# A change to a kernel

A Trainium2 kernel in raw Bass. Each change is traced through the code before it is run; then its result is given, and at the end why.

## The inputs

From the reference program:

~~~python
kernel_name = 'mk_gnn_preln_d2_gnn_r8_b52c8a'
~~~

The reference program's inputs, by name, type and shape:

~~~text
x: float32 [6250, 128]
src: int32 [106250]
dst: int32 [106250]
edge_attr_128: float32 [106250, 128]
edge_weight: float32 [106250]
L0_gnn_W_msg: float32 [384, 128]
L0_gnn_W_self: float32 [128, 128]
L1_gnn_W1_l: float32 [128, 128]
L1_gnn_b1_l: float32 [128]
L1_gnn_W1_r: float32 [128, 128]
L1_gnn_W2_l: float32 [128, 128]
L1_gnn_b2_l: float32 [128]
L1_gnn_W2_r: float32 [128, 128]
~~~

## The kernel

This version passes the check below. Parts that the changes do not touch are left out, as marked.

~~~python
from contextlib import ExitStack
import numpy as np
import concourse.bass as bass
from concourse import mybir
from concourse.alu_op_type import AluOpType as ALU
F32 = mybir.dt.float32
I32 = mybir.dt.int32
F32R = mybir.dt.float32r
BF16 = mybir.dt.bfloat16
U8 = mybir.dt.uint8
ACT = mybir.ActivationFunctionType
AX = mybir.AxisListType
N = 6250
E = 106250
D = 128
NB = 49
NP = NB * 128
NT = 831
EP = NT * 128
# ... lines 20 to 24 left out
NG = 70
EPS = 1e-5
ND = 3
NPR = 7
NCOV = 6
NU = 3
NK = 4
NDG = 2
NVS = 2
VB = 8
BG = 38
BM = 36
NPQ = 6
KW = BM // 4
NKW = 13 - KW
# ... lines 40 to 48 stand in the diff
SPACE = 3
WM = 1.5
MEND = 30
# ... lines 52 to 58 stand in the diff
    "give.act": -1, "block_mix.act": 3, "load_q.dve": 3, "block_mix.dve": 1,
    "count.pe": 1, "load_group.sp": 5, "load_group.dve": 1,
# ... lines 61 to 69 stand in the diff
NR = 2
def spread(n):
    f = min(max(n / N, 0.0), 1.0)
    return 6.0 * (2 * 50000 * f * (1 - f)) ** 0.5 + 60
def node_span(e0, e1):
    lo = 0
    while lo < N and 17 * (lo + 1) + spread(lo + 1) <= e0:
        lo += 1
    hi = lo
    while hi < NP and 17 * hi - spread(hi) <= e1:
        hi += 1
    return lo, hi
def cover_blocks():
    out = []
    for g in range(NG):
        lo, hi = node_span(1536 * g, min(1536 * g + 1535, EP - 1))
        hi = min(hi, PADN + 1)
        out.append((lo // 128, min((hi + 127) // 128, NB)))
# ... lines 88 to 97 left out
def constants():
# ... lines 99 to 109 left out
    for g, (a, b) in enumerate(cov):
# ... lines 111 to 120 left out
def layout(x, src, dst, ea, ew, wm, ws, w1l, b1, w1r, w2l, b2, w2r):
    pad = EP - E
    srcp = np.concatenate([src, np.zeros(pad, np.int32)])
    dstp = np.concatenate([dst, np.full(pad, PADN, np.int32)])
    ewp = np.concatenate([ew, np.zeros(pad, np.float32)])
# ... lines 126 to 149 left out
    return {
        "x": np.concatenate([x, np.zeros((NP - N, D), np.float32)]),
        "ea": np.concatenate([ea, np.zeros((pad, D), np.float32)]),
# ... lines 153 to 161 left out
        "wts": np.concatenate([ws, wm[0:D], wm[D:2 * D], wm[2 * D:], w1l.T, w1r.T, w2l.T, w2r.T], 1),
        "bia": np.ascontiguousarray(np.broadcast_to(np.concatenate([b1, b2])[None], (128, 2 * D))),
    }
def build(nc, A, out):
    ctx = ExitStack()
    def sb(name, shape, dt, where=ctx):
        return where.enter_context(nc.sbuf_tensor(name, shape, dt))
    def sem(name):
        return ctx.enter_context(nc.semaphore(name))
    def dram(name, shape, dt):
        return nc.dram_tensor(name, shape, dt, kind="Internal").ap()
    h_d = dram("h_d", (NP, D), F32)
    x1_d = dram("x1_d", (NP, D), F32)
    c_d = dram("c_d", (NB, 128, NB, 128), U8)
# ... lines 176 to 179 left out
    g1_d = dram("g1_d", (NP, D), F32)
    g2_d = dram("g2_d", (NP, D), F32)
    r1_d = dram("r1_d", (NP, D), F32)
    r2_d = dram("r2_d", (NP, D), F32)
    with ctx:
        ps = [ctx.enter_context(nc.psum_tensor(f"ps{i}", [128, 512], F32)) for i in range(4)]
        pc = ctx.enter_context(nc.psum_tensor("pc", [128, 4, 512], F32))
# ... lines 187 to 189 left out
        W = sb("W", [128, 8, D], F32)
        bia = sb("bia", [128, 2, D], F32)
# ... lines 192 to 213 left out
        OH = sb("OH", [128, 2, NCOV, 128], F32)
# ... lines 215 to 218 left out
        def scope(*shapes):
            with ExitStack() as part:
                return [sb(n, shape, dt, part) for n, shape, dt in shapes]
        hi, = scope(("hi", [128, NB, D], F32R))
        H = sb("H", [128, NB, D], F32)
        rows, rcm, win, wew, wdl, wky = scope(
            ("rows", [128, NWC, 128], I32), ("rcm", [128, NWC, 128], F32), ("win", [128, KW, 256], I32),
            ("wew", [128, NKW, 384], I32), ("wdl", [128, NWC, 128], F32), ("wky", [128, NWC, 128], F32))
        lo, Ut, sp7 = scope(("lo", [128, NB, D], F32R), ("Ut", [128, NU, 4, QG, 128], U8), ("sp7", [128, 2, 7, D], F32))
        Cb = sb("Cb", [128, 2, NB, 128], U8)
        Jt = sb("Jt", [128, NJ, 8, 196], BF16)
        Rt = sb("Rt", [128, NR, 16, 128], BF16)
        RW = sb("RW", [128, 2, 2, 8, 128], BF16)
        Sq = sb("Sq", [128, 2, 12, 32], F32)
# ... lines 233 to 241 stand in the diff
        sdt = sb("sdt", [128, 2], I32, slo)
        swt = sb("swt", [128, 1], F32, slo)
        sdf = sb("sdf", [128, 1], F32, slo)
        sR = sb("sR", [128, 258], F32, slo)
        sdg = sb("sdg", [128, 128], F32, slo)
        sel = sb("sel", [128, 128], F32, slo)
        stp = sb("stp", [128, 128], F32, slo)
        sfm = sb("sfm", [128, 4], F32, slo)
        sid = sb("sid", [128, 1], I32, slo)
        sO = sb("sO", [128, 258], F32, slo)
# ... lines 252 to 276 left out
        dix, wre, i196 = scope(("dix", [128, NIDX - NT], I32), ("wre", [128, NMW], F32), ("i196", [128, 196], BF16))
# ... lines 278 to 308 left out
        def common_sp(e):
# ... lines 310 to 316 left out
            e.dma_start(W[:, :, :], A["wts"].rearrange("p (k f) -> p k f", f=D)).then_inc(s_lw, 16)
            e.dma_start(bia[:, :, :], A["bia"].rearrange("p (k f) -> p k f", f=D)).then_inc(s_lw, 16)
# ... lines 319 to 321 left out
        def common_dve(e):
# ... lines 323 to 346 left out
            def stats(c):
                i = c % 2
                e.wait_ge(s_xc[c], 16)
                for b in range(7):
                    last = e.bn_stats(st[:, i, b, :], H[:, 7 * c + b, :])
                link(e, last)
                for b in range(7):
                    last = e.bn_aggr(mv[:, i, b, :], st[:, i, b, :])
                link(e, last)
# ... lines 356 to 384 left out
        def common_act(e):
# ... lines 386 to 388 left out
            def apply(c):
                e.wait_ge(s_rs, c + 1)
                for b in range(7):
                    last = e.activation(H[:, 7 * c + b, :], H[:, 7 * c + b, :], ACT.Relu,
                                        bias=nm[:, c % 2, b:b + 1], scale=rs[:, c % 2, b:b + 1])
                last.then_inc(s_ln, 1)
# ... lines 395 to 421 left out
        def turns():
# ... lines 423 to 428 left out
            def edge_steps(table, acc, width, first):
                def turn(e, t):
                    return e.dma_start(sdt[:, :], rows_of(rec2, t))
                def gather(e, t):
                    return e.indirect_dma_start(sR[:, 0:128], None, table, bass.IndirectOffsetOnAxis(sdt[:, 0:1], 0))
# ... lines 434 to 436 left out
                steps = [("sp", turn), ("pool", gather)]
# ... lines 438 to 508 left out
            last = sage(s2_d, g2_d, 6) + [
# ... lines 510 to 519 left out
            return [
# ... lines 521 to 528 left out
                loop(NB - 1, *last, store(out, sy[:, :])),
                once(*[(en, lambda e, b, f=f: f(e, NB - 1)) for en, f in last],
                     ("sp", lambda e, b: e.dma_start(out[128 * (NB - 1):N, :], sy[0:rest, :]))),
            ]
        def general(me):
            def run(e):
# ... lines 535 to 545 left out
                def body(g, n, steps, i):
                    for s, (who, f) in enumerate(steps):
                        if who == me:
# ... lines 549 to 552 left out
                            if who == "pool":
                                ins.then_inc(s_pd[g], 16)
                                own = sum(w == "pool" for w, _ in steps)
                                nth = sum(w == "pool" for w, _ in steps[:s + 1])
# ... lines 557 to 564 left out
                for g, (n, steps) in enumerate(groups):
                    if any(who == me for who, _ in steps):
# ... lines 567 to 580 left out
        def task(name, **parts):
            for who, part in parts.items():
                for i, f in enumerate(part if isinstance(part, list) else [part]):
                    tasks.append((nt[0] + lag.get(name + "." + who, 0) + i * lag.get(name, 0), who, f))
        def tick():
            nt[0] += 1
# ... lines 587 to 590 left out
        assert max(final[b] - first[b] + 1 for b in range(NB)) <= NCOV
        NGP = final[BM - 1] + 1
        GQ0 = first[BM]
        NGQ = NG - GQ0
# ... lines 595 to 603 left out
        s_one, s_sw, s_p1, s_pe, s_oh, s_p2, s_ab, s_tr, s_tb, s_li0, s_rd, s_x1, s_q2, s_r2 = [
            sem(n) for n in ("s_one", "s_sw", "s_p1", "s_pe", "s_oh", "s_p2", "s_ab", "s_tr", "s_tb", "s_li0", "s_rd",
                             "s_x1", "s_q2", "s_r2")]
        s_iv, s_tab, s_tt, s_te, s_cn, s_cr, s_jr, s_cm, s_ce, s_sq1, s_q1, s_qe, s_mm = [
            sem(n) for n in ("s_iv", "s_tab", "s_tt", "s_te", "s_cn", "s_cr", "s_jr", "s_cm", "s_ce", "s_sq1", "s_q1",
                             "s_qe", "s_mm")]
# ... lines 610 to 664 left out
        def flip_tables(i):
# ... lines 666 to 669 left out
            def pe(e):
# ... lines 671 to 673 left out
                for k in range(n):
                    last = e.transpose(ps[2][:, 128 * k:128 * k + 128], src[:, k0 + k, :], ident)
                last.then_inc(s_tt, 1)
# ... lines 677 to 682 left out
        def flip_weights():
            bank = hand(2, s_te, 9)
            def pe(e):
                bank(e)
                for k in range(NKW):
                    last = e.transpose(ps[2][:, 128 * k:128 * k + 128], wewr[:, k, :, 2].bitcast(F32), ident)
                last.then_inc(s_tt, 1)
            def dve(e):
                o = 32 * BM - 128 * KW
# ... lines 692 to 724 left out
        def load_group(g):
            s = g % ND
            def sp(e):
                if g >= ND:
                    e.wait_ge(s_p1, g - ND + 1)
                edge_rows(e, Dt[:, :, :, 128:256], s, g, s_ea)
            def pool(e):
# ... lines 732 to 734 left out
                if g >= ND:
                    e.wait_ge(s_p1, g - ND + 1)
# ... lines 737 to 740 left out
            def dve(e):
                if g >= ND:
                    e.wait_ge(s_p1, g - ND + 1)
                slot_weights(e, Sw, s, g).then_inc(s_sw, 1)
            task("load_group", sp=sp, pool=pool, dve=dve)
        def level1(g):
# ... lines 747 to 749 left out
            def pe(e):
# ... lines 751 to 756 left out
                for j in range(3):
                    for i in range(nw):
                        t = 3 * i + j
                        last = e.matmul(ps[0][32 * i:32 * i + 32, 0:257], Sw[:, s, t, :], Dt[:, s, t, :],
                                        start=(j == 0), stop=(j == 2), skip_group_check=True)
                last.then_inc(s_p1, 1)
            def act(e):
                e.wait_ge(s_p1, g + 1)
                gone = [b for b in range(BM) if first[b] <= g - NPR]
                if gone:
                    assert all(final[b] < g for b in gone)
                    e.wait_ge(s_p2, seq[gone[-1]] + 1)
                e.activation(Pt[0:32 * nw, g % NPR, :], ps[0][0:32 * nw, 0:257], ACT.Copy).then_inc(s_pe, 1)
            task("level1", pe=pe, act=act)
        def load_q(x):
            s = x % 2
            def sp(e):
                if x >= 2:
                    e.wait_ge(s_q1, x - 1)
                edge_rows(e, Dq[:, :, :, 0:128], s, GQ0 + x, s_eq)
            def dve(e):
                if x >= 2:
                    e.wait_ge(s_q1, x - 1)
                slot_weights(e, Sq, s, GQ0 + x).then_inc(s_sq1, 1)
            task("load_q", sp=sp, dve=dve)
        def level1_q(x):
# ... lines 783 to 786 left out
            def pe(e):
# ... lines 788 to 790 left out
                for j in range(3):
                    for i in range(nw):
                        t = 3 * i + j
                        last = e.matmul(ps[0][32 * i:32 * i + 32, 0:129], Sq[:, s, t, :], Dq[:, s, t, :],
                                        start=(j == 0), stop=(j == 2), skip_group_check=True)
                last.then_inc(s_q1, 1)
            def act(e):
                e.wait_ge(s_q1, x + 1)
                gone = [b for b in range(BM, NB) if first[b] <= g - NPQ]
                if gone:
                    assert all(final[b] < g for b in gone)
                    e.wait_ge(s_p2, seq[gone[-1]] + 1)
                e.activation(Pq[0:32 * nw, x % NPQ, :], ps[0][0:32 * nw, 0:129], ACT.Copy).then_inc(s_qe, 1)
            task("level1_q", pe=pe, act=act)
        seq = {}
        def block_sum(b):
            n = len(seq)
            seq[b] = n
            gs = range(first[b], final[b] + 1)
            bank = hand(1, s_ab, n + 1)
            width, off = (257, 0) if b < BM else (129, 128)
            def rows_in(g):
                return 32 * (group_tiles(g) // 3)
            def dve(e):
                if n >= 2:
                    e.wait_ge(s_p2, n - 1)
                for i, g in enumerate(gs):
                    r = rows_in(g)
                    last = e.tensor_scalar(OH[0:r, n % 2, i, :], iota[0:r, :], 128.0 * b, rowid[0:r, g:g + 1],
                                           ALU.add, ALU.is_equal)
                last.then_inc(s_oh, 1)
            def pe(e):
                e.wait_ge(s_oh, n + 1)
                if b < BM:
# ... lines 825 to 828 left out
                for i, g in enumerate(gs):
                    r = rows_in(g)
                    rhs = Pt[0:r, g % NPR, :] if b < BM else Pq[0:r, (g - GQ0) % NPQ, :]
                    last = e.matmul(ps[1][:, 0:width], OH[0:r, n % 2, i, :], rhs, start=(i == 0),
                                    stop=(i == len(gs) - 1))
                last.then_inc(s_p2, 1)
            def act(e):
                e.wait_ge(s_p2, n + 1)
# ... lines 837 to 844 left out
            task("block_sum", dve=dve, pe=pe, act=act, sp=sp)
        flipped = set()
        def block_flip(b):
            flipped.add(b)
            n = seq[b]
            bank = hand(1, s_tb, n + 1)
            if b >= BM:
                hand(2, s_tb, n + 1)
            def pe(e):
# ... lines 854 to 857 left out
                for o, t in enumerate((AB[:, n % 2, 0:128], AB[:, n % 2, 128:256], H[:, b, :])):
                    if o or b < BM:
                        last = e.transpose(ps[1][:, 128 * o:128 * o + 128], t, ident)
                last.then_inc(s_tr, 1)
            def act(e):
                if n >= 2:
                    e.wait_ge(s_li0, n - 1)
                if b >= BM:
                    e.wait_ge(s_mm, 7 * (b - BM + 1))
# ... lines 867 to 873 left out
        def block_mix(b):
            n = seq[b]
# ... lines 876 to 917 left out
            task("block_mix", pe=pe, dve=[product, add, moments, variance], sp=[sp], act=[act])
        def block_norm(b):
            n = seq[b]
# ... lines 921 to 947 left out
            task("block_norm", dve=[inverse, ratio, newton, refined, bias], act=[act])
        turn_of = {}
# ... lines 950 to 953 left out
        def give(L, b):
            m = len(turn_of)
            turn_of[L, b] = m
# ... lines 957 to 968 left out
            task("give", pe=pe, act=act)
        def give_r(L, b):
            m = turn_of[L, b]
# ... lines 972 to 986 left out
            task("give_r", pe=pe, dve=dve, sp=sp)
        plain_blocks = list(range(BG))
        order = []
        for i in range(NB - BM):
            take_ = plain_blocks[MEND * i // (NB - BM):MEND * (i + 1) // (NB - BM)]
            order += [(BM + i, True)] + [(b, False) for b in take_]
# ... lines 993 to 995 left out
        parts = [(i, v) for i in range(len(octs)) for v in range(2)]
# ... lines 997 to 1003 left out
        def hot(i):
            k, mine = octs[i]
            def dve(e):
# ... lines 1007 to 1014 left out
                if mine:
                    m = k - 4 * BM
                    if m >= 2:
                        e.wait_ge(s_cm, 2 * (octs.index((k - 2, True)) + 1))
# ... lines 1019 to 1022 left out
                    for part, to in ((1, RW[:, m % 2, 0, :, :]), (2, RW[:, m % 2, 1, :, :]), (0, own)):
                        e.tensor_tensor(pairs(to), pairs(own), each(wpp[:, part, 8 * (m % 4):8 * (m % 4) + 8, :], 64), ALU.mult)
# ... lines 1025 to 1029 left out
        def count(t):
            i, v = parts[t]
            k, mine = octs[i]
            b = k // 4
            m = k - 4 * BM
            n = None if mine else count_blocks.index(b)
            def pe(e):
# ... lines 1037 to 1039 left out
                for j in range(4):
                    w = 4 * v + j
                    dst = pc[:, 2 * (t % 2) + j // 2, 256 * (j % 2):256 * (j % 2) + 196]
                    J = Jt[:, i % NJ, w, :]
                    own = Rt[:, i // 2 % NR, w + 8 * (i % 2), :]
                    if mine:
                        e.matmul(dst, own, J, start=True, stop=False)
                        e.matmul(dst, RW[:, m % 2, 0, w, :], J, start=False, stop=False)
                        last = e.matmul(dst, RW[:, m % 2, 1, w, :], J, start=False, stop=True)
                    else:
                        last = e.matmul(dst, own, J, start=True, stop=True)
                last.then_inc(s_cm, 1)
            def act(e):
# ... lines 1053 to 1055 left out
                if mine and b > BM:
                    e.wait_ge(s_mm, 7 * (b - BM))
                o = 32 * (k % 4) + 16 * v
                dst = Mt[:, :, o:o + 16] if mine else Cb[:, n % 2, :, o:o + 16]
                src = pc[:, 2 * (t % 2):2 * (t % 2) + 2, :].rearrange("p x (w c) -> p (x w) c", c=256)[:, :, 0:196]
# ... lines 1061 to 1072 left out
        def weigh(b, j):
            bank = hand(2, s_iv, 1) if j == 0 else None
            def pe(e):
                if j == 0:
                    bank(e)
                    e.wait_ge(s_ce, 2 * (octs.index((4 * b + 3, True)) + 1))
                    if b == BM:
                        e.wait_ge(s_ln, 7)
                for q in range(7 * j, 7 * j + 7):
                    last = e.matmul(ps[2][:, 0:128], H[:, q, :], Mt[:, q, :], start=(q == 0), stop=(q == NB - 1))
                last.then_inc(s_mm, 1)
            task("weigh", pe=pe)
        stages = (block_sum, block_flip, block_mix, block_norm, lambda b: give(0, b), lambda b: give_r(0, b))
        s_u = [sem(f"s_u{i}") for i in range(NU)]
        s_s7 = [sem(f"s_s7{i}") for i in range(2)]
        s_gg = [sem(f"s_gg{i}") for i in range(NDG)]
        s_rl = [sem(f"s_rl{i}") for i in range(4)]
        s_xl = [sem(f"s_xl{i}") for i in range(4)]
        s_out = [sem(f"s_out{i}") for i in range(2)]
        s_ka, s_kv, s_dm, s_hl, s_hv, s_ge, s_ll, s_y, s_mx, s_ex, s_lg, s_v2, s_o = [
            sem(n) for n in ("s_ka", "s_kv", "s_dm", "s_hl", "s_hv", "s_ge", "s_ll", "s_y", "s_mx", "s_ex", "s_lg",
                             "s_v2", "s_o")]
        s_sg, s_g1, s_ge1, s_go2, s_g2, s_gv = [
            sem(n) for n in ("s_sg", "s_g1", "s_ge1", "s_go2", "s_g2", "s_gv")]
        NQG = NB // QG
        late_q = list(range((BM - 6) // 7, (BM - 1) // 7 + 1))
        QO = [[q for q in range(NQG) if q not in late_q] + late_q]
        last_q = sorted(set(b // 7 for b in range(BG - 4, BG)))
        QO.append([q for q in range(NQG) if q not in last_q] + last_q)
# ... lines 1102 to 1121 stand in the diff
                    all_counts(e)
                if i >= NU:
                    unit_done(e, 2 * (i - NU))
                    unit_done(e, 2 * (i - NU) + 1)
                e.dma_start(Ut[:, i % NU, 0:len(bs), :, :].rearrange("p b q d -> p b (q d)"),
                            c_d[bs[0]:bs[-1] + 1, :, QG * qg:QG * qg + QG, :].rearrange("b p q d -> p b (q d)"))\
                    .then_inc(s_u[i % NU], 16)
            task("load_counts", sp=sp)
        def cast(t):
            i = t // 2
            q0, q1 = HALF[t % 2]
# ... lines 1133 to 1139 stand in the diff
                dst = Kt[:, t % NK, 0:q1 - q0, 0:128 * n].rearrange("p q (b d) -> p q b d", d=128)
                src = Ut[:, i % NU, 0:n, q0:q1, :].rearrange("p b q d -> p q b d")
                if unit_by[t] == "dve":
                    e.tensor_copy(dst, src).then_inc(s_kv, 1)
                else:
                    e.activation(dst, src, ACT.Copy).then_inc(s_ka, 1)
            task("cast", **{unit_by[t]: go})
        def split_load(L, x):
            n = 7 * L + x
            j = QO[L][x]
            def sp(e):
                if n == 0:
                    all_counts(e)
                    e.wait_ge(s_q1, NGQ)
                stored(e, s_gs, [turn_of[L, b] for b in range(7 * j, 7 * j + 7)])
                if n >= 2:
                    e.wait_ge(s_hv, n - 1)
                e.dma_start(sp7[:, n % 2, :, :], blocks((g1_d, g2_d)[L])[:, 7 * j:7 * j + 7, :])\
                    .then_inc(s_s7[n % 2], 16)
            task("split_load", sp=sp)
        def split(L, x):
            n = 7 * L + x
            j = QO[L][x]
            sl = slice(7 * j, 7 * j + 7)
            def free(e):
                e.wait_ge(s_s7[n % 2], 16 * (n // 2 + 1))
                if L == 0:
# ... lines 1167 to 1173 stand in the diff
            def dve(e):
                free(e)
                e.wait_ge(s_hl, n + 1)
                e.tensor_tensor(lo[:, sl, :], sp7[:, n % 2, :, :], hi[:, sl, :].bitcast(F32), ALU.subtract)\
                    .then_inc(s_hv, 1)
# ... lines 1179 to 1185 stand in the diff
            n = 128 * len(chunk_of(i))
            def pe(e):
                unit_done(e, t)
                if c == 0:
                    e.wait_ge(s_hv, 7 * L + x + 1)
# ... lines 1191 to 1202 stand in the diff
            task("dense", pe=pe)
        ll_of_chunk = {}
# ... lines 1205 to 1214 stand in the diff
            n = group_tiles(g)
            z = L * NGG + x
            s = z % NDG
            T = [128, n, 32]
            def pool(e):
                if x == 0:
                    if L == 0:
                        e.wait_ge(s_p1, NGP)
                        e.wait_ge(s_p2, NB)
                    stored(e, s_gs, [turn_of[L, b] for b in range(NB)])
                if z >= NDG:
                    e.wait_ge(s_g1, z - NDG + 1)
                for t in range(n):
                    c = 12 * g + t
                    e.indirect_dma_start(Dg[:, s, t, :], None, (g1_d, g2_d)[L],
                                         bass.IndirectOffsetOnAxis(idx[:, c:c + 1], 0)).then_inc(s_gg[s], 16)
            def dve(e):
                if z == 0:
                    e.wait_ge(s_p1, NGP)
                    e.wait_ge(s_p2, NB)
                if z >= NDG:
                    e.wait_ge(s_g1, z - NDG + 1)
                e.tensor_tensor(Sg[:, s, 0:n, :], con[:, CI32:CI32 + 32].unsqueeze(1).broadcast_to(T),
                                drel[:, 12 * g:12 * g + n].unsqueeze(2).broadcast_to(T), ALU.is_equal)\
                    .then_inc(s_sg, 1)
            task("gather", pool=pool, dve=dve)
        gcount = {}
        tot = [0] * NDG
        for z in range(2 * NGG):
            tot[z % NDG] += 16 * group_tiles(groups[z % NGG])
            gcount[z] = tot[z % NDG]
        gsum_of = {}
        def gather1(L, x):
            g = groups[x]
            nw = group_tiles(g) // 3
            z = L * NGG + x
            s = z % NDG
            bank = hand(0, s_ge1, z + 1)
            def pe(e):
# ... lines 1254 to 1256 left out
                for j in range(3):
                    for i in range(nw):
                        last = e.matmul(ps[0][32 * i:32 * i + 32, 0:D], Sg[:, s, 3 * i + j, :], Dg[:, s, 3 * i + j, :],
                                        start=(j == 0), stop=(j == 2), skip_group_check=True)
                last.then_inc(s_g1, 1)
            def act(e):
                e.wait_ge(s_g1, z + 1)
                if x >= NPR:
                    gone = [b for b in range(BG, NB) if first[b] <= g - NPR]
                    assert all(final[b] < g for b in gone)
# ... lines 1267 to 1270 left out
                e.activation(Pg[0:32 * nw, x % NPR, :], ps[0][0:32 * nw, 0:D], ACT.Copy).then_inc(s_ge1, 1)
            task("gather1", pe=pe, act=act)
        gll = {}
        def gather_sum(L, b):
# ... lines 1275 to 1279 left out
            def dve(e):
                e.wait_ge(s_p2, NB)
                if y >= 2:
                    e.wait_ge(s_g2, y - 1)
                for i, g in enumerate(gs):
                    n = rows_in(g)
                    last = e.tensor_scalar(OH[0:n, y % 2, i, :], iota[0:n, :], 128.0 * b, rowid[0:n, g:g + 1],
                                           ALU.add, ALU.is_equal)
                last.then_inc(s_go2, 1)
            bank = hand(1, s_gv, y + 1)
            def pe(e):
                e.wait_ge(s_go2, y + 1)
                e.wait_ge(s_ge1, L * NGG + groups.index(final[b]) + 1)
                bank(e)
                for i, g in enumerate(gs):
                    n = rows_in(g)
                    last = e.matmul(ps[1][:, 0:D], Pg[0:n, groups.index(g) % NPR, :], OH[0:n, y % 2, i, :],
                                    start=(i == 0), stop=(i == len(gs) - 1))
                last.then_inc(s_g2, 1)
            def act(e):
# ... lines 1300 to 1302 left out
                e.activation(gT[:, y % 2, :], ps[1][:, 0:D], ACT.Copy).then_inc(s_gv, 1)
            task("gather_sum", dve=dve, pe=pe, act=act)
# ... lines 1305 to 1307 left out
        came = [[0, 0] for _ in range(4)]
        def load_terms(L, bs, kind):
            n = nload[kind]
            nload[kind] += 1
            slot = 2 * kind + n % 2
            came[slot][0] += 16
            came[slot][1] += 16 * L
            for o, b in enumerate(bs):
                terms[L, b] = (kind, n, slot, o, *came[slot])
            def sp(e):
                if n >= 2:
                    e.wait_ge(*freed[kind, n - 2])
                stored(e, s_rr, [turn_of[L, b] for b in bs])
                if n < 2 and L == 0:
                    e.wait_ge(s_p2, NB)
                    e.wait_ge(s_mm, 7 * (NB - BM))
                b0, b1 = 128 * bs[0], 128 * bs[-1] + 128
                e.dma_start(rl[:, slot, 0:len(bs), :], blocks((r1_d, r2_d)[L][b0:b1, :])).then_inc(s_rl[slot], 16)
                if L == 1:
                    e.dma_start(x2[:, slot, 0:len(bs), :], blocks(x1_d[b0:b1, :])).then_inc(s_xl[slot], 16)
            task("load_terms", sp=sp)
        nll = [0]
        vplan = []
        def apply_w(L, b):
            m = nll[0]
            nll[0] += 1
            mine = m - L * NB
            if b < BG:
                c = [b in bs for bs in chunks].index(True)
                k = L * NCK + c
                lhs = aT[:, k % 2, 128 * (b - chunks[c][0]):128 * (b - chunks[c][0]) + 128]
                if b == chunks[c][-1]:
                    ll_of_chunk[k] = m + 1
            else:
# ... lines 1342 to 1348 stand in the diff
            def pe(e):
                if b < BG:
                    e.wait_ge(s_ge, k + 1)
                else:
                    e.wait_ge(s_gv, y + 1)
                if m == 0:
                    e.wait_ge(s_ce, len(parts))
                if m >= 2:
                    e.wait_ge(s_y, m - 1)
                e.matmul(p, lhs, W[:, 4 + 2 * L, :], start=True, stop=True).then_inc(s_ll, 1)
            def dve(e):
# ... lines 1360 to 1368 left out
                ins = e.scalar_tensor_tensor(u, p, invc[:, b:b + 1], rl[:, slot, o, :], ALU.mult, ALU.add)
                if L == 0:
                    ins.then_inc(s_y, 1)
                else:
                    ins.then_inc(s_y, 1)
                    e.wait_ge(s_y, m + 1)
                    e.tensor_reduce(mxs[:, b:b + 1], u, AX.X, ALU.max, negate=True).then_inc(s_mx, 1)
                    e.wait_ge(s_xl[slot], count_x)
                    e.wait_ge(s_mx, mine + 1)
                    v, w = divmod(mine, VB)
                    if v >= NVS and w == 0:
                        e.wait_ge(s_out[v % NVS], 16 * vplan_dmas[v - NVS])
                    e.scalar_tensor_tensor(vs[:, v % NVS, w, :], u, mxs[:, b:b + 1], x2[:, slot, o, :],
                                           ALU.add, ALU.add).then_inc(s_v2, 1)
            def act(e):
# ... lines 1384 to 1388 left out
                else:
# ... lines 1390 to 1392 left out
                    e.activation(xe[:, mine % 2, :], u, ACT.Exp, bias=mxs[:, b:b + 1],
                                 accum_out=sms[:, mine:mine + 1]).then_inc(s_ex, 1)
            if L == 1:
                vplan.append(b)
            task("apply_w", pe=pe, dve=dve, act=act)
        vplan_dmas = {}
        def finish_log(v):
            m0, m1 = VB * v, min(VB * v + VB, NB)
            def act(e):
                e.wait_ge(s_ex, m1)
                e.activation(lns[:, m0:m1], sms[:, m0:m1], ACT.Ln).then_inc(s_lg, 1)
            task("finish_log", act=act)
        def finish(v):
# ... lines 1406 to 1408 left out
            for o, b in enumerate(bs):
                if runs and b == runs[-1][1] + runs[-1][2] and b != NB - 1:
                    runs[-1][2] += 1
                else:
                    runs.append([o, b, 1])
            vplan_dmas[v] = len(runs) + (vplan_dmas[v - NVS] if v >= NVS else 0)
            def dve(e):
                e.wait_ge(s_lg, v + 1)
                e.wait_ge(s_v2, m1)
                for m in range(m0, m1):
                    last = e.tensor_scalar(vs[:, v % NVS, m - m0, :], vs[:, v % NVS, m - m0, :], lns[:, m:m + 1], None,
                                           ALU.subtract)
                last.then_inc(s_o, 1)
            def sp(e):
                e.wait_ge(s_o, v + 1)
                for o, b, n in runs:
                    if b == NB - 1:
                        e.dma_start(out[128 * b:N, :], vs[0:N - 128 * b, v % NVS, o, :]).then_inc(s_out[v % NVS], 16)
                    else:
                        e.dma_start(blocks(out[128 * b:128 * (b + n), :]), vs[:, v % NVS, o:o + n, :])\
                            .then_inc(s_out[v % NVS], 16)
            task("finish", dve=dve, sp=sp)
        ncast = [0]
        def casts_to(n):
            while ncast[0] < min(n, 4 * NI):
                cast(ncast[0])
                ncast[0] += 1
# ... lines 1436 to 1441 stand in the diff
        nfin = [0]
        def step():
            tick()
            slot[0] += 1
            while follow and follow[0][0] <= slot[0]:
                follow.pop(0)[1]()
            if line:
                line.pop(0)()
        def later(n, f):
            follow.append((slot[0] + n, f))
            follow.sort(key=lambda item: item[0])
        def after_w(L, b):
            apply_w(L, b)
            if L == 0:
                later(1, lambda: give(1, b))
                later(2, lambda: give_r(1, b))
            elif len(vplan) % VB == 0 or len(vplan) == NB:
                v = nfin[0]
                nfin[0] += 1
                later(1, lambda: finish_log(v))
                later(3, lambda: finish(v))
        def take_group(L, x):
            gather1(L, x)
            if x + NDG < NGG:
                gather(L, x + NDG)
            for b in range(BG, NB):
                if final[b] == groups[x]:
                    line.append(lambda b=b: (gather_sum(L, b), load_terms(L, [b], 1)))
                    line.append(lambda b=b: after_w(L, b))
        task("take_group", dve=slots)
        task("take_group", dve=windows, sp=cnt_out)
# ... lines 1473 to 1477 left out
        flight = []
        ready = []
        done = [0, 0]
        def advance(gap):
            for f in flight:
                f[2] -= 1
                if f[2] <= 0:
                    stages[f[1]](f[0])
                    f[1] += 1
                    f[2] = min(gap, GAPS[f[1] - 1])
            flight[:] = [f for f in flight if f[1] < len(stages)]
            if ready and not any(f[1] < 3 for f in flight):
                b = ready.pop(0)
                block_sum(b)
                flight.append([b, 1, min(gap, GAPS[0])])
        extra = []
        nq = [0]
        def extra_for(b):
            while nq[0] <= final[b] - GQ0:
                x = nq[0]
                nq[0] += 1
                if x == 0:
                    extra.append(lambda: load_q(0))
                    extra.append(lambda: load_q(1))
                extra.append(lambda x=x: (level1_q(x), load_q(x + 2) if x + 2 < NGQ else None))
            for j in range(7):
                extra.append(lambda j=j: weigh(b, j))
            extra.append(lambda: ready.append(b))
        def more():
            if any(b >= BM and b not in flipped for b in list(seq) + ready):
                for _ in range(SPACE):
                    tick()
                advance(1)
            else:
                extra.pop(0)()
        weight = [WM if octs[i][1] else 1.0 for i, v in parts]
        weight = [sum(weight[:t + 1]) for t in range(len(parts))]
        for _ in range(8):
            tick()
        for g in range(NGP):
            for u in range(SUB):
                if u == 0:
                    level1(g)
                    if g + ND < NGP:
                        load_group(g + ND)
                    ready += [b for b in range(BM) if final[b] == g]
                if g == 1 and u == 1:
                    flip_counts()
                part = (g - G0 + (u + 1) / SUB) / (NGP - GE - G0)
                k = sum(x <= part * weight[-1] for x in weight) if part > 0 else 0
                while done[1] < k:
                    i = parts[done[1]][0]
                    mine = octs[i][1]
                    while done[0] < min(i + 1 + LEAD, len(octs)):
                        hot(done[0])
                        done[0] += 1
                    while extra and mine:
                        more()
                    count(done[1])
                    done[1] += 1
                    tick()
                    advance(99)
                    if done[1] % 8 == 0 and mine:
                        extra_for(octs[i][0] // 4)
# ... lines 1542 to 1606 stand in the diff
                step()
                step()
            if L == 0:
                while any((1, b) not in turn_of for q in QO[1][0:2] for b in range(7 * q, 7 * q + 7)):
                    step()
# ... lines 1612 to 1617 stand in the diff
            step()
        assert nll[0] == 2 * NB and nfin[0] == (NB + VB - 1) // VB
        def direct(me):
            def run(e):
                for _, who, part in sorted(tasks, key=lambda item: item[0]):
                    if who == me:
                        part(e)
                if me == "sp":
                    for v in (nfin[0] - 2, nfin[0] - 1):
                        e.wait_ge(s_out[v % NVS], 16 * vplan_dmas[v])
            return run
        with nc.Block() as block:
            @block.sync
            def _(e):
# ... lines 1632 to 1634 left out
            def _(e):
# ... lines 1636 to 1638 left out
            def _(e):
# ... lines 1640 to 1642 left out
            def _(e):
# ... lines 1644 to 1646 left out
            def _(e):
# ... lines 1648 to 1651 left out
def kernel(**inputs):
# ... lines 1653 to 1658 left out
    out = nc.dram_tensor("out", (N, D), F32, kind="ExternalOutput").ap()
# ... lines 1660 to 1662 left out
~~~

## The check

Each version is built for the chip and then run in the instruction-level simulator with its race detector on. The run must end, and the outputs must be finite and agree with the reference within bounds. A version can fail by a data race, a semaphore race, a deadlock, NaN or inf, wrong values, a read of memory that it has not written, or a refusal by the build. The simulator fills memory that was never written with NaN and refuses most reads of bytes that still belong to an earlier tile. The race detector takes semaphore waits and drains, with what follows from them, as order. Queue order serves between TensorE's matmuls and transposes, except in the row-tile case below; on another engine it does not order a compute instruction's write after an earlier compute instruction's read, whatever the distance. It also counts as data races, when nothing orders them, two engines on one PSUM bank and 32-partition quadrant, reads included; two matmuls from different row tiles of one tiling mode into one bank and quadrant; and two Pool instructions in which different Q7 cores both read or both write the same 16 partitions, the cores being counted from each operand's start partition. A wait on an engine's compute instruction covers its earlier compute instructions. Most reads of SBUF or PSUM bytes last written under another tensor's name are refused, padding included.

## Change 1, to the kernel above

~~~diff
--- before.py
+++ after.py
@@ -40,9 +40,8 @@
 NMW = 32 * (NB - BM)
 START0 = 15
 G0 = 1
-GE = 4
+GE = 6
 SUB = 8
-SPE = 4
 LEAD = 1
 GAPS = (5, 5, 6, 4, 4, 6)
 EVERY = 3
@@ -52,7 +51,10 @@
 UC = 0.37
 UF = 0.3
 PACE = 12
-NSPL = 5
+NX = (5, 4)
+AHEAD = 3
+NDEN = 27
+KPAD = 83424
 START1 = 16
 LAG = {
     "block_sum.dve": -6, "hot.dve": -2, "block_norm.dve": -3, "count.act": 1,
@@ -61,9 +63,8 @@
 }
 LAG2 = {
     "gather_sum.dve": -8, "split.dve": 2, "gather_sum.pe": 1, "give.act": -1,
-    "gather1.act": -2, "gather.dve": 1, "give_r.dve": -2, "block_mix.act": -2,
-    "block_norm.act": -2, "block_sum.dve": 7, "gather_sum.act": -1, "gather1.pe": -1,
-    "give.pe": 1, "block_norm.dve": -1,
+    "gather1.act": -2, "gather.dve": 1, "give_r.dve": -2, "gather_sum.act": -1, "gather1.pe": -1,
+    "give.pe": 1,
 }
 QG = 7
 NJ = 3
@@ -233,9 +234,10 @@
         chk, ck1, ck2, ck3, cnd = scope(
             ("chk", [128, NCHK], I32), ("ck1", [128, 832], F32), ("ck2", [128, 832], I32), ("ck3", [128, 832], I32),
             ("cnd", [128, NWC, NCAND], F32))
-        vs, mxs, sms, lns, Kt, Dg, Sg, Pg, gT, aT, ut, xe, x2, rl = scope(
+        pad, Kt = scope(("pad", [128, KPAD], U8), ("Kt", [128, NK, 4, 512], F32R))
+        vs, mxs, sms, lns, Dg, Sg, Pg, gT, aT, ut, xe, x2, rl = scope(
             ("vs", [128, NVS, VB, D], F32), ("mxs", [128, NB], F32), ("sms", [128, NB], F32), ("lns", [128, NB], F32),
-            ("Kt", [128, NK, 4, 512], F32R), ("Dg", [128, NDG, 12, D], F32), ("Sg", [128, NDG, 12, 32], F32),
+            ("Dg", [128, NDG, 12, D], F32), ("Sg", [128, NDG, 12, 32], F32),
             ("Pg", [128, NPR, D], F32), ("gT", [128, 2, D], F32), ("aT", [128, 2, 512], F32),
             ("ut", [128, 2, D], F32), ("xe", [128, 2, D], F32), ("x2", [128, 4, 4, D], F32), ("rl", [128, 4, 4, D], F32))
         slo = ExitStack()
@@ -1102,20 +1104,29 @@
         odd = BG % 4
         chunks = [list(range(b, b + 4)) for b in range(odd, BG, 4)]
         if odd:
-            chunks.insert(1, list(range(odd)))
+            chunks.insert(AHEAD, list(range(odd)))
         NCK = len(chunks)
         NI = NQG * NCK
+        units = []
+        for L in range(2):
+            for xs in (range(NX[L]), range(NX[L], NQG)):
+                units += [(L * NCK + c, x) for c in range(AHEAD) for x in xs]
+            units += [(L * NCK + c, x) for c in range(AHEAD, NCK) for x in range(NQG)]
+        unit_at = {u: i for i, u in enumerate(units)}
         HALF = ((0, 4), (4, 7))
         groups = list(range(first[BG], NG)) if BG < NB else []
         NGG = len(groups)
         def chunk_of(i):
-            return chunks[i // NQG % NCK]
+            return chunks[units[i][0] % NCK]
+        def q_group(i):
+            k, x = units[i]
+            return QO[k // NCK][x]
         unit_by = [("act", "dve")[t % 2] for t in range(4 * NI)]
         unit_nth = [unit_by[:t + 1].count(unit_by[t]) for t in range(4 * NI)]
         def unit_done(e, t):
             e.wait_ge(s_kv if unit_by[t] == "dve" else s_ka, unit_nth[t])
         def load_counts(i):
-            qg = QO[i // NI][i % NQG]
+            qg = q_group(i)
             bs = chunk_of(i)
             def sp(e):
                 if i == 0:
@@ -1133,7 +1144,9 @@
             n = len(chunk_of(i))
             def go(e):
                 if t < NK:
-                    e.wait_ge(s_p1, NGP)
+                    e.wait_ge(s_mm, 7 * (NB - BM))
+                    e.wait_ge(s_q1, NGQ)
+                    e.wait_ge(s_p2, max(seq[b] for b in range(BM, NB)) + 1)
                 e.wait_ge(s_u[i % NU], 16 * (i // NU + 1))
                 if t >= NK:
                     e.wait_ge(s_dm, t - NK + 1)
@@ -1167,7 +1180,7 @@
                     e.wait_ge(s_tr, max(seq[b] for b in range(7 * j, 7 * j + 7)) + 1)
                     e.wait_ge(s_mm, 7 * (NB - BM))
                 else:
-                    e.wait_ge(s_dm, 2 * (NI - NQG + QO[0].index(j) + 1))
+                    e.wait_ge(s_dm, 2 * (unit_at[NCK - 1, QO[0].index(j)] + 1))
             def act(e):
                 free(e)
                 e.activation(hi[:, sl, :], sp7[:, n % 2, :, :], ACT.Copy).then_inc(s_hl, 1)
@@ -1179,7 +1192,7 @@
             task("split", act=act, dve=dve)
         def dense(t):
             i = t // 2
-            k, x = divmod(i, NQG)
+            k, x = units[i]
             L, c = divmod(k, NCK)
             qg = QO[L][x]
             q0, q1 = HALF[t % 2]
@@ -1191,12 +1204,12 @@
                 if x == 0 and t % 2 == 0:
                     if k == 0:
                         e.wait_ge(s_ce, len(parts))
-                    if k >= 2:
-                        e.wait_ge(s_ge, k - 1)
+                    if k >= AHEAD:
+                        e.wait_ge(s_ge, k - AHEAD + 1)
                 for j in range(q0, q1):
                     q = QG * qg + j
                     for part in (hi, lo):
-                        last = e.matmul(pc[:, k % 2, 0:n], part[:, q, :], Kt[:, t % NK, j - q0, 0:n],
+                        last = e.matmul(pc[:, k % AHEAD, 0:n], part[:, q, :], Kt[:, t % NK, j - q0, 0:n],
                                         start=(x == 0 and t % 2 == 0 and j == 0 and part is hi),
                                         stop=(x == 6 and j == 6 and part is lo))
                 last.then_inc(s_dm, 1)
@@ -1205,10 +1218,10 @@
         def take(k):
             n = 128 * len(chunks[k % NCK])
             def dve(e):
-                e.wait_ge(s_dm, 2 * NQG * (k + 1))
+                e.wait_ge(s_dm, 2 * (unit_at[k, NQG - 1] + 1))
                 if k >= 2:
                     e.wait_ge(s_ll, ll_of_chunk[k - 2])
-                e.tensor_copy(aT[:, k % 2, 0:n], pc[:, k % 2, 0:n]).then_inc(s_ge, 1)
+                e.tensor_copy(aT[:, k % 2, 0:n], pc[:, k % AHEAD, 0:n]).then_inc(s_ge, 1)
             task("take", dve=dve)
         def gather(L, x):
             g = groups[x]
@@ -1342,7 +1355,7 @@
                 y = gsum_of[L, b]
                 lhs = gT[:, y % 2, :]
                 gll[y] = m + 1
-            p = pc[:, 2 + m % 2, 0:128]
+            p = ps[3][:, 0:128] if m % 2 else pc[:, AHEAD, 0:128]
             u = ut[:, m % 2, :]
             kind, n, slot, o, count_r, count_x = terms[L, b]
             freed[kind, n] = (s_y, m + 1) if L == 0 else (s_v2, mine + 1)
@@ -1436,6 +1449,12 @@
                 i = ncast[0] // 2
                 if ncast[0] % 2 == 0 and i + NU - 1 < 2 * NI:
                     load_counts(i + NU - 1)
+        nden = [0]
+        def dense_unit():
+            t = nden[0]
+            nden[0] += 1
+            casts_to(t + NK)
+            dense(t)
         line = []
         follow = []
         slot = [0]
@@ -1542,65 +1561,75 @@
                 if extra and (g * SUB + u) % EVERY == 0:
                     more()
                 tick()
-                advance(99)
-                if g == NGP - 4 and u == 0:
+                advance(1 if g == NGP - 1 else 99)
+                if g == NGP - GE and u == 0:
+                    assert done[1] == len(parts)
+                    while extra:
+                        more()
                     for i in range(NU):
                         load_counts(i)
-                if g >= NGP - 4:
-                    j = (g - NGP + 4) * SUB + u
-                    if j % SPE == 0 and j // SPE < NSPL + 1:
-                        while j == 0 and extra:
-                            more()
-                        if j // SPE < NSPL:
-                            split_load(0, j // SPE)
-                        if j // SPE >= 1:
-                            split(0, j // SPE - 1)
+                if g >= NGP - GE and not (g == NGP - 1 and u):
+                    j = (g - NGP + GE) * SUB + u
+                    if j == 3:
+                        casts_to(NK - 1)
+                    if j % 3 == 0 and j // 3 < NX[0] + 2:
+                        if j // 3 < NX[0]:
+                            split_load(0, j // 3)
+                        if j // 3 >= 2:
+                            split(0, j // 3 - 2)
+                    while nden[0] < min((j - 9) * NDEN // ((GE - 1) * SUB - 9), NDEN):
+                        dense_unit()
         assert done == [len(octs), len(parts)] and not extra
-        def tail_step():
-            advance(1)
-            if ready or flight:
-                line.insert(0, tail_step)
-            else:
-                for x in range(min(NDG, NGG)):
-                    gather(0, x)
         for _ in range(12):
             tick()
         lag.clear()
         lag.update(LAG2)
-        casts_to(NK - 1)
-        line.append(tail_step)
+        pre = 2 * AHEAD * NX[0]
+        nsl = [NX[0], NX[0]]
+        while ready or flight or nden[0] < pre:
+            advance(1)
+            tick()
+            if nsl[0] < NQG and all((0, b) in turn_of for b in range(7 * QO[0][nsl[0]], 7 * QO[0][nsl[0]] + 7)):
+                split_load(0, nsl[0])
+                nsl[0] += 1
+            if nden[0] < pre:
+                dense_unit()
+        for x in range(min(NDG, NGG)):
+            gather(0, x)
         for L in range(2):
             clock = 0.0
             start = (START0, START1)[L]
             gnext = 0
-            for c in range(NCK):
-                k = L * NCK + c
-                for qg in range(NQG):
-                    i = k * NQG + qg
-                    if qg == 4:
-                        load_terms(L, chunks[c], 0)
-                    if c == 0:
-                        if (L == 1 or qg + 2 >= NSPL) and qg + 2 < 7:
-                            j = QO[L][qg + 2]
-                            while any((L, b) not in turn_of for b in range(7 * j, 7 * j + 7)):
-                                step()
-                            split_load(L, qg + 2)
-                        if (L == 1 or qg + 1 >= NSPL) and qg + 1 < 7:
-                            split(L, qg + 1)
-                    for t in (2 * i, 2 * i + 1):
-                        casts_to(t + NK)
-                        tick()
-                        dense(t)
+            for i in range(L * NI + nden[0] // 2 * (1 - L), L * NI + NI):
+                k, x = units[i]
+                c = k % NCK
+                if x == (NX[L] if c < AHEAD else 4):
+                    load_terms(L, chunks[c], 0)
+                if c == 0:
+                    part = NX[L] if x < NX[L] else NQG
+                    while nsl[0] < min(x + 3, part):
+                        while any((L, b) not in turn_of for b in range(7 * QO[L][nsl[0]], 7 * QO[L][nsl[0]] + 7)):
+                            step()
+                        split_load(L, nsl[0])
+                        nsl[0] += 1
+                    while nsl[1] < min(x + 2, part):
+                        split(L, nsl[1])
+                        nsl[1] += 1
+                for t in (2 * i, 2 * i + 1):
+                    casts_to(t + NK)
+                    tick()
+                    dense(t)
+                    step()
+                    clock += len(chunks[c]) * UC + UF
+                while gnext < NGG and clock > start + PACE * (gnext + 1) + 3:
+                    take_group(L, gnext)
+                    gnext += 1
+                if x == NQG - 1:
+                    while k >= 2 and k - 2 not in ll_of_chunk:
                         step()
-                        clock += len(chunks[c]) * UC + UF
-                    while gnext < NGG and clock > start + PACE * (gnext + 1) + 3:
-                        take_group(L, gnext)
-                        gnext += 1
-                while k >= 2 and k - 2 not in ll_of_chunk:
-                    step()
-                take(k)
-                for b in chunks[c]:
-                    line.append(lambda L=L, b=b: after_w(L, b))
+                    take(k)
+                    for b in chunks[c]:
+                        line.append(lambda L=L, b=b: after_w(L, b))
             while gnext < NGG:
                 take_group(L, gnext)
                 gnext += 1
@@ -1612,6 +1641,7 @@
                 split_load(1, 0)
                 split_load(1, 1)
                 split(1, 0)
+                nsl = [2, 1]
                 for x in range(min(NDG, NGG)):
                     gather(1, x)
         while line or follow:
~~~

### Trace

**Step 1. Hunks in order.**
- Constants: GE 4→6, SPE and NSPL removed, NX=(5,4), AHEAD=3, NDEN=27, KPAD=83424 added.
- LAG2 loses its `block_mix`, `block_norm` and `block_sum` entries. LAG is unchanged.
- SBUF: `Kt` moves behind `pad`; Dg, Sg, Pg and the rest move down 32768 bytes.
- `units` reorders the dense work. `cast` waits on s_mm, s_q1 and s_p2 instead of s_p1.
- `split` for L=1 and `take` compute their s_dm counts from `unit_at`.
- `dense` and `take` use pc bank k % 3; `apply_w` uses pc bank 3 or ps[3].
- New `dense_unit`. The last group calls `advance(1)`; dense work starts inside the group loop.
- `tail_step` becomes a loop after the lag change; the main loop walks `units`.

**Step 2. Does the assert hold under GE=6?** At g = NGP-7, u = 7, `part` is (NGP-GE-G0)/(NGP-GE-G0) = 1.0. All weights are multiples of 0.5, so k = len(parts) and `assert done[1] == len(parts)` holds one iteration later.

**Step 3. Dense banks.** k = 0, 1, 2 use banks 0, 1, 2. k = 3 reuses bank 0 after `e.wait_ge(s_ge, k - AHEAD + 1)` = 1, which is take(0). The middle case k = 10 waits for 8, which is take(7), in the same bank 1. The last, k = 19, waits for 17, which is take(16). Each bank has its own `start`, and the Trainium skill's PSUM page says that first_mm clears only the output's bank, so interleaved groups stay whole. `count` used all four banks; k == 0 waits for s_ce and later matmuls follow on the TensorE queue.

**Step 4. Counts.** `dense` runs in t order, so s_dm = t+1 after unit t. `take` waits for 2*(unit_at[k,6]+1), which covers x = 6. NCK = 10 (nine chunks of four, plus [0,1] inserted at 3), so chunk 9 is the last L=0 reader of every q group. The L=1 split wait is right.

**Step 5. SBUF.** `Kt` spans 83424..116192 from the base after `Sq`. The vs group sums to 8192+588+12288+3072+3584+1024+4096+1024+1024+8192+8192 = 51276 bytes, so they do not overlap. What `Kt` overlays is in left-out lines. Its three waits cover the readers of Mt (weigh), Dq (level1_q) and Pq (block_sum), but the addresses are not visible. Dg keeps its s_p1 and s_p2 waits, and rl keeps s_p2 and s_mm.

**Step 6. ps[3].** Odd m now writes `ps[3][:, 0:128]` guarded by `s_y >= m-1`. Other users of ps[3] stand in left-out lines, so this stays open.

**Step 7. Split loads.** late_q = [4, 5], so QO[0] = [0,1,2,3,6,4,5]. Loads 0..4 come at j = 0, 3, 6, 9, 12 and splits at j = 6..18. `dense` t = 8 (x = 4) comes at j = 20, after its split at 18. The s_hv waits are therefore met in schedule order.

**Step 8. Does `advance(1)` in the last group fit the lags in force?** A task is placed at `nt[0] + lag.get(name + "." + who, 0) + i * lag.get(name, 0)`, and `direct` sorts each engine's program by that number. `lag.clear()` comes only after the group loop, so LAG's `"block_norm.dve": -3`, `"block_mix.dve": 1` and `"block_mix.act": 3` apply in group NGP-1, taking LAG as the loop's table. There is no plain "block_mix" or "block_norm" key, so all DVE parts of one stage share one tick.

With `advance(99)`, mix to norm is GAPS[2] = 6 advances, at least 6 ticks. Mix at t puts product..variance on DVE at t+1 and ACT at t+3; norm at t+6 puts inverse..bias on DVE at t+3. Variance precedes inverse.

With `advance(1)`, `min(gap, GAPS[f[1] - 1])` gives 1, and each u makes a single `tick()`, counts and extras being finished. Mix at t has DVE at t+1; norm at t+1 has DVE at t-2. The DVE program holds inverse, ratio, newton, refined and bias of a block three ticks before that block's product, add, moments and variance.

**Step 9. Does a block really meet this?** `final[35]` defines NGP, so block 35 is ready only at g = NGP-1. Block 34's span end is near 35*2176+910 = 77070, /1536 = 50; block 35's is near 79231, /1536 = 51, so NGP = 52. If 34 starts at g = 50, u = 0:
- It flips at u = 5 with five advances left, and mixes at g = 51, u = 2. Its gap is now 1.
- Norm(34) comes at u = 3, with DVE at u = 0; mix(34) DVE is at u = 3.
- Block 35 sums at u = 2, flips at u = 3, mixes at u = 4 (DVE u = 5), and norms at u = 5 (DVE u = 2).

With another phase: a block just summed before u = 0 has at most five advances to flip, then mixes at about u = 5 and norms at u = 6. If 34 has mixed already, 35 sums at u = 0, mixes at u = 2 and norms at u = 3. In every phase some block mixes and norms inside the eight steps under LAG.

**Step 10. What follows on the machine?** The Trainium skill's VectorE page describes a strict FIFO queue, and says that a same-engine read-after-write needs a semaphore. Norm works on the variance of its own block; the bodies are left out, but inverse, ratio and newton need it, directly or through ACT's block_mix part at t+3. A wait for that value stands in front of the instructions that produce it, on the same queue. DVE stops there; PE, ACT and SP then wait for norm, give and the splits. Without such a wait it would be a stale read instead, but this code guards each stage by semaphores.

**Step 11. Is the later tail affected too?** After `lag.update(LAG2)` the block stages have lag 0; mix and norm are in order at one tick each. Old tail stages ran there, with their own LAG2 entries, so the inversion belongs to the last group only.

**Step 12. Weighing.** Bank rotation, counts and unit order close. The Kt placement and ps[3] stay open behind unseen lines. The inverted DVE order of block_norm against block_mix comes before either in the run and holds on every schedule. The forecast is a deadlock; the reservation is that the waits inside the two stages are not visible.

Verdict before the run: it deadlocks (chance of passing: 30 in 100).

### Result

The version deadlocked.

~~~text
DeadlockException: Deadlock detected!
simulate(): machine quiescent with 17 timeline(s) still parked — deadlock:
  Core 0: DVE waits for ACT, ACT waits for PE, PE waits for DVE.
  The program has branches, so an instruction said to be still to come may never run.
  Core 0: DVE is stuck at I-21732 (EventSemaphore, just before kernel.py:928): s_q2 (Sem165) is 47 and must be >= 48. ACT I-4112 (Activation, kernel.py:919) would add 1, but comes 10 instructions after I-4096, where ACT is stuck; 1 more instruction would add to it.
  Core 0: ACT is stuck at I-4096 (EventSemaphore, just before kernel.py:842): s_p2 (Sem158) is 48 and must be >= 49. PE I-11820 (Matmult, kernel.py:834) would add 1, but comes 7 instructions after I-11811, where PE is stuck.
  Core 0: PE is stuck at I-11811 (Matmult, kernel.py:886): s_pq (Sem190) is 46 and must be >= 47. DVE I-21744 (TensorTensor, kernel.py:985) would add 1, but comes 7 instructions after I-21732, where DVE is stuck; 51 more instructions would add to it.
  Core 0: PL is stuck at I-17221 (EventSemaphore, just before kernel.py:1242): s_p2 (Sem158) is 48 and must be >= 49. PE I-11820 (Matmult, kernel.py:834) would add 1, but comes 7 instructions after I-11811, where PE is stuck.
  Core 0: SP is stuck at I-1077 (DMACopy, kernel.py:988): s_pq (Sem190) is 46 and must be >= 47. DVE I-21744 (TensorTensor, kernel.py:985) would add 1
~~~

## Trying a fix

Step 8 found it: in the last group `"block_norm.dve": -3` passes `"block_mix.dve": 1` at one tick per advance. DVE then waits for s_q2 48, whose ACT add stands behind s_p2 49, behind PE's s_pq 47, behind DVE itself. Norm needs the six ticks of `GAPS[2]`.

~~~diff
--- before.py
+++ after.py
@@ -1562,4 +1562,6 @@
                     more()
                 tick()
+                for _ in range(max(GAPS) - 1 if g == NGP - 1 else 0):
+                    tick()
                 advance(1 if g == NGP - 1 else 99)
                 if g == NGP - GE and u == 0:
~~~

Six ticks per advance put mix on DVE at t+1 and on ACT at t+3, and norm on DVE at t+3. No stage gap in ticks is below that of `GAPS`, and the stages still advance once per pass. SBUF and counts stay. The risk is what the deadlock hid: `ps[3]` in apply_w against left-out users, the place of `Kt`, and one tick per stage in the tail if blocks remain. Chance of passing: 58 in 100.

The patched version deadlocked.

~~~text
DeadlockException: Deadlock detected!
simulate(): machine quiescent with 9 timeline(s) still parked — deadlock:
  Core 0: DVE waits for PE, PE waits for ACT, ACT waits for DVE.
  The program has branches, so an instruction said to be still to come may never run.
  Core 0: DVE is stuck at I-22382 (TensorScalarPtr, kernel.py:1299): s_g2 (Sem225) is 8 and must be >= 9. PE I-13468 (Matmult, kernel.py:1309) would add 1, but comes 13 instructions after I-13449, where PE is stuck; 13 more instructions would add to it.
  Core 0: PE is stuck at I-13449 (EventSemaphore, just before kernel.py:963): s_h (Sem186) is 93 and must be >= 94. ACT I-4766 (Activation, kernel.py:1401) would add 1, but comes 1 instruction after I-4765, where ACT is stuck; 4 more instructions would add to it.
[cut]
~~~

### A second try, on top of the first

The first fault is gone; a second, which it hid, now shows. DVE is in `gather_sum` with y = 10, waiting for s_g2 9, which y = 8 adds. Likely its PE part stands behind a layer-two give awaiting s_h 94, whose `apply_w` ACT part needs a DVE part behind y = 10. `"gather_sum.dve": -8` is safe only when y-2 lies about ten ticks back. The new loop starts after 30 dense halves with clock 0, so L = 0 ends near 186, not 239. Groups 13 to 16, with thresholds 186 to 222, likely fall to `while gnext < NGG`, two steps each, and blocks 46 and 48 close in groups 13 and 16. A repair can supply ticks there. Crediting the clock instead would take three groups at one tick; pacing this loop also covers L = 1.

~~~diff
--- before.py
+++ after.py
@@ -1634,4 +1634,6 @@
                         line.append(lambda L=L, b=b: after_w(L, b))
             while gnext < NGG:
+                for _ in range(PACE):
+                    step()
                 take_group(L, gnext)
                 gnext += 1
~~~

Twelve steps before each leftover group, with the two after it, put y = 8 and y = 10 some forty ticks apart, so the lead of eight no longer passes the PE part it waits for. The steps also drain `line` and `follow`; no count or space changes. The risk is layer two, which has not run to its end: split order. Chance of passing: 64 in 100.

The patched version passed the check.

The run confirms that both orders clear together; the second hunk was not run alone, and the patched version was not run on a chip. It cures both deadlocks, giving up the last group's one-tick cadence and the close spacing of leftover groups. "Norm needs the six ticks" is too strict: four suffice for mix before norm. The try's link through give rests on left-out lines, and the message is cut before it names the wait of ACT, so that part of the second cycle is inferred. "Pacing this loop also covers L = 1" is empty here: with `START1` the last threshold is 223 and that layer's clock reaches about 239, so it leaves no group over. `more()`, with `SPACE` = 3 and `advance(1)`, could still invert a pair.

## Why change 1 failed

Parts sort by tick plus lag, and the skill's PSUM page gives VectorE and ScalarE strict FIFO queues and matmuls in program order. So within one engine's program no wait may sort ahead of work that its increment needs, directly or through other engines. A chip would hang too.

Before the change, `advance(99)` kept the gaps of `GAPS` while LAG applied, outside the `advance(1)` of `more()`, and the tail came after `lag.clear()`. For the gathers, the clock ran from the first unit and passed the last group's threshold, so groups stayed `PACE` apart.

The trace in hindsight. The forecast of a deadlock was right, and steps 8 and 9 decided it. The trace did not find the second deadlock: it checked banks, counts and unit order, but not how the 30 dense halves done before the loop shift `clock` against the group thresholds.

Step 10, "VectorE page describes a strict FIFO queue": the PSUM and TensorE pages say that. Its "A wait for that value stands in front of the instructions that produce it, on the same queue" leaves the link open: the wait is on `s_q2`, which ACT's `block_mix` part adds, and the reported cycle then runs through ACT's `block_sum` wait and PE, which the step did not find.

Step 10 guessed at left-out stage bodies; the result confirms a semaphore wait there. Step 11's "the block stages have lag 0" is too wide: LAG2 still has `"give.act": -1`, `"give.pe": 1` and `"give_r.dve": -2`; it holds for sum, flip, mix and norm. Step 12's "comes before either in the run" is false for `Kt`: `if j == 3:` with `casts_to(NK - 1)` places the first casts in group NGP-6. The doubts of steps 5 and 6 brought no failure: the patched version leaves the `Kt` placement and ps[3] as the change made them, and passes.

To carry over. When a change shortens the gap between pipeline stages, or skips part of the loop whose clock spaces them, in a kernel that sorts tasks by tick plus a per-engine lag, recompute each dependent pair of tasks on each engine under the lag table then in force, and check that no wait sorts ahead, in its own engine's program, of work there that its increment needs, also through other engines.
